# Softmax normalisation of the attention output divided between the Vector and Scalar engines, with the score-maximum turns of the batch loop re-spaced

A Trainium2 kernel in raw Bass, reviewed for correctness before it was run.

## The reference

~~~python
import numpy as np
import jax
import jax.numpy as jnp
def _softmax(x, axis=-1):
    return jax.nn.softmax(x, axis=axis)
def _gelu(x):
    return jax.nn.gelu(x, approximate=True)
def _silu(x):
    return jax.nn.silu(x)
def _sigmoid(x):
    return jax.nn.sigmoid(x)
def _layernorm(x, axis=-1, eps=1e-05):
    m = jnp.mean(x, axis=axis, keepdims=True)
    v = jnp.var(x, axis=axis, keepdims=True)
    return (x - m) / jnp.sqrt(v + eps)
def _scatter_add(tgt, idx, src, axis=0):
    return tgt.at[idx].add(src)
def _segment_sum(src, seg, n):
    return jax.ops.segment_sum(src, seg, n)
kernel_name = 'mk_flamingo_gated_d1_seqx_r8_6fd95e'
def setup_inputs(seed: int=0):
    np.random.seed(seed)
    _w = jnp.asarray
    def _rec_inputs():
        import jax
        import jax.numpy as jnp
        _rk = jax.random.key(seed)
        x = -0.0003929 + 0.9999 * jax.random.normal(jax.random.fold_in(_rk, 1), (32, 56, 256), jnp.float32)
        _lenS = 56 - jax.random.randint(jax.random.fold_in(_rk, 7), (32,), 0, max(1, 56 // 4) + 1, jnp.int32)
        _lenS2 = 1500 - jax.random.randint(jax.random.fold_in(_rk, 8), (32,), 0, max(1, 1500 // 4) + 1, jnp.int32)
        _ctx_1024P = jax.random.normal(jax.random.fold_in(_rk, 11), (32, 16, 128), jnp.float32)
        _ctx_1024c = jax.random.dirichlet(jax.random.fold_in(_rk, 511), 0.3 * jnp.ones((16,), jnp.float32), (32, 1500))
        _ctx_1024t = jnp.einsum('bsk,bkd->bsd', _ctx_1024c, _ctx_1024P)
        _ctx_1024t = _ctx_1024t * jax.lax.rsqrt(jnp.mean(jnp.square(_ctx_1024t)) + 1e-12) * 0.953939
        ctx_1024 = -0.000494167 + 1.00018 * (_ctx_1024t + 0.3 * jax.random.normal(jax.random.fold_in(_rk, 611), (32, 1500, 128), jnp.float32))
        _validS = jnp.arange(56)[None, :] < _lenS[:, None]
        _validS2 = jnp.arange(1500)[None, :] < _lenS2[:, None]
        _causal = jnp.tril(jnp.ones((56, 56), dtype=bool))
        mask_BxS2_bf1 = jnp.ones((32, 1500), dtype=bool)
        _g = jax.random.normal(jax.random.fold_in(_rk, 9001), (2, 1), jnp.float32)
        _g = jnp.sign(_g) * jnp.maximum(jnp.abs(_g), 1.0) + (_g == 0) * 1.0
        g_xattn = _g[0]
        g_ffn = _g[1]
        return (x, ctx_1024, mask_BxS2_bf1, g_xattn, g_ffn)
    x, ctx_1024, mask_BxS2_bf1, g_xattn, g_ffn = _rec_inputs()
    def _L0_xattn_setup():
        import jax, jax.numpy as jnp
        import numpy as np
        N_HEADS = 16
        N_KV_HEADS = 8
        HEAD_DIM = 128
        D_TEXT = 256
        D_VISION = 128
        GROUPS = N_HEADS // N_KV_HEADS
        key = jax.random.key(seed)
        ks = jax.random.split(key, 6)
        B, T_text, T_vis = (4, 256, 72)
        text_hidden = jax.random.normal(ks[0], (B, T_text, D_TEXT), dtype=jnp.float32)
        vision_tokens = jax.random.normal(ks[1], (B, T_vis, D_VISION), dtype=jnp.float32)
        vision_mask = jnp.ones((B, T_vis), dtype=bool)
        s = 0.02
        Wq = jax.random.normal(ks[2], (D_TEXT, N_HEADS * HEAD_DIM), dtype=jnp.float32) * s
        Wk = jax.random.normal(ks[3], (D_VISION, N_KV_HEADS * HEAD_DIM), dtype=jnp.float32) * s
        Wv = jax.random.normal(ks[4], (D_VISION, N_KV_HEADS * HEAD_DIM), dtype=jnp.float32) * s
        Wo = jax.random.normal(ks[5], (N_HEADS * HEAD_DIM, D_TEXT), dtype=jnp.float32) * s
        return {'text_hidden': text_hidden, 'vision_tokens': vision_tokens, 'vision_mask': vision_mask, 'Wq': Wq, 'Wk': Wk, 'Wv': Wv, 'Wo': Wo}
    _L0_xattn_all = _L0_xattn_setup()
    _L0_xattn_in = {k: v for k, v in _L0_xattn_all.items() if k in ('Wq', 'Wk', 'Wv', 'Wo')}
    del _L0_xattn_all
    def _L0_ffn_setup():
        import jax, jax.numpy as jnp
        import numpy as np
        E = 8
        K = 2
        DIM = 256
        INTER = 176
        N_SHARED = 2
        STD = 0.02
        key = jax.random.key(seed)
        ks = jax.random.split(key, 9)
        B, S = (2, 256)
        return {'x': jax.random.normal(ks[0], (B, S, DIM), dtype=jnp.float32), 'gate_w': jax.random.normal(ks[1], (E, DIM), dtype=jnp.float32) * STD, 'router_bias': jnp.zeros((E,), dtype=jnp.float32), 'W1': jax.random.normal(ks[2], (E, DIM, INTER), dtype=jnp.float32) * STD, 'W3': jax.random.normal(ks[3], (E, DIM, INTER), dtype=jnp.float32) * STD, 'W2': jax.random.normal(ks[4], (E, INTER, DIM), dtype=jnp.float32) * STD, 'sw1': jax.random.normal(ks[5], (N_SHARED * INTER, DIM), dtype=jnp.float32) * STD, 'sw3': jax.random.normal(ks[6], (N_SHARED * INTER, DIM), dtype=jnp.float32) * STD, 'sw2': jax.random.normal(ks[7], (DIM, N_SHARED * INTER), dtype=jnp.float32) * STD}
    _L0_ffn_all = _L0_ffn_setup()
    _L0_ffn_in = {k: v for k, v in _L0_ffn_all.items() if k in ('gate_w', 'router_bias', 'W1', 'W3', 'W2', 'sw1', 'sw3', 'sw2')}
    del _L0_ffn_all
    return {'x': x, 'ctx_1024': ctx_1024, 'mask_BxS2_bf1': mask_BxS2_bf1, 'g_xattn': g_xattn, 'g_ffn': g_ffn, 'L0_xattn_Wq': _L0_xattn_in['Wq'], 'L0_xattn_Wk': _L0_xattn_in['Wk'], 'L0_xattn_Wv': _L0_xattn_in['Wv'], 'L0_xattn_Wo': _L0_xattn_in['Wo'], 'L0_ffn_gate_w': _L0_ffn_in['gate_w'], 'L0_ffn_router_bias': _L0_ffn_in['router_bias'], 'L0_ffn_W1': _L0_ffn_in['W1'], 'L0_ffn_W3': _L0_ffn_in['W3'], 'L0_ffn_W2': _L0_ffn_in['W2'], 'L0_ffn_sw1': _L0_ffn_in['sw1'], 'L0_ffn_sw3': _L0_ffn_in['sw3'], 'L0_ffn_sw2': _L0_ffn_in['sw2']}
def reference(x, ctx_1024, mask_BxS2_bf1, g_xattn, g_ffn, L0_xattn_Wq, L0_xattn_Wk, L0_xattn_Wv, L0_xattn_Wo, L0_ffn_gate_w, L0_ffn_router_bias, L0_ffn_W1, L0_ffn_W3, L0_ffn_W2, L0_ffn_sw1, L0_ffn_sw3, L0_ffn_sw2):
    import jax
    import jax.numpy as jnp
    def _L0_xattn_ref(text_hidden, vision_tokens, vision_mask, Wq, Wk, Wv, Wo):
        import jax, jax.numpy as jnp
        import numpy as np
        N_HEADS = 16
        N_KV_HEADS = 8
        HEAD_DIM = 128
        D_TEXT = 256
        D_VISION = 128
        GROUPS = N_HEADS // N_KV_HEADS
        B, T_text, _ = text_hidden.shape
        T_vis = vision_tokens.shape[1]
        scale = jnp.float32(np.sqrt(HEAD_DIM))
        q = (text_hidden @ Wq).reshape(B, T_text, N_HEADS, HEAD_DIM).transpose(0, 2, 1, 3)
        k = (vision_tokens @ Wk).reshape(B, T_vis, N_KV_HEADS, HEAD_DIM).transpose(0, 2, 1, 3)
        v = (vision_tokens @ Wv).reshape(B, T_vis, N_KV_HEADS, HEAD_DIM).transpose(0, 2, 1, 3)
        k = jnp.repeat(k, GROUPS, axis=1)
        v = jnp.repeat(v, GROUPS, axis=1)
        scores = jnp.einsum('bhtd,bhsd->bhts', q, k) / scale
        mask = vision_mask[:, None, None, :]
        scores = jnp.where(mask, scores, -jnp.inf)
        attn = jax.nn.softmax(scores, axis=-1)
        attn = jnp.nan_to_num(attn, nan=0.0)
        out = jnp.einsum('bhts,bhsd->bhtd', attn, v)
        out = out.transpose(0, 2, 1, 3).reshape(B, T_text, N_HEADS * HEAD_DIM)
        return out @ Wo
    def _L0_ffn_ref(x, gate_w, router_bias, W1, W3, W2, sw1, sw3, sw2):
        import jax, jax.numpy as jnp
        import numpy as np
        E = 8
        K = 2
        DIM = 256
        INTER = 176
        N_SHARED = 2
        STD = 0.02
        B, S, D = x.shape
        X = x.reshape(-1, D)
        T = X.shape[0]
        logits = jnp.einsum('td,ed->te', X, gate_w)
        scores = jax.nn.sigmoid(logits)
        sel = scores + router_bias[None, :]
        _, idx = jax.lax.top_k(sel, K)
        w = jnp.take_along_axis(scores, idx, axis=1)
        w = w / jnp.clip(jnp.sum(w, axis=-1, keepdims=True), 1e-12)
        gate_full = jnp.zeros((T, E), dtype=w.dtype).at[jnp.arange(T)[:, None], idx].set(w)
        h1 = jnp.einsum('td,edh->eth', X, W1)
        h3 = jnp.einsum('td,edh->eth', X, W3)
        y = jnp.einsum('eth,ehd->etd', jax.nn.silu(h1) * h3, W2)
        out = jnp.einsum('etd,te->td', y, gate_full)
        shared = jnp.einsum('th,dh->td', jax.nn.silu(jnp.einsum('td,hd->th', X, sw1)) * jnp.einsum('td,hd->th', X, sw3), sw2)
        out = out + shared
        return out.reshape(B, S, D)
    x = x + jnp.tanh(g_xattn[0]) * _L0_xattn_ref(_layernorm(x, axis=-1), ctx_1024, mask_BxS2_bf1, L0_xattn_Wq, L0_xattn_Wk, L0_xattn_Wv, L0_xattn_Wo)
    x = x + jnp.tanh(g_ffn[0]) * _L0_ffn_ref(_layernorm(x, axis=-1), L0_ffn_gate_w, L0_ffn_router_bias, L0_ffn_W1, L0_ffn_W3, L0_ffn_W2, L0_ffn_sw1, L0_ffn_sw3, L0_ffn_sw2)
    return x
_drawn_inputs = setup_inputs
def setup_inputs(seed=0):
    import zlib
    import numpy as np
    out = dict(_drawn_inputs(seed))
    spreads = {'L0_ffn_router_bias': (0.0, 0.8)}
    factors = {'L0_xattn_Wq': 8.0,
     'L0_xattn_Wk': 8.0,
     'L0_ffn_gate_w': 7.545,
     'L0_ffn_W1': 6.131,
     'L0_ffn_W3': 6.076,
     'L0_ffn_W2': 6.059,
     'L0_ffn_sw1': 3.061,
     'L0_ffn_sw3': 3.027,
     'L0_ffn_sw2': 3.028}
    for name, (base, spread) in spreads.items():
        noise = np.random.default_rng([zlib.crc32(name.encode()), seed]).standard_normal(out[name].shape)
        drawn = base * np.exp(spread * noise) if base else spread * noise
        out[name] = jnp.asarray(drawn.astype(out[name].dtype))
    for name, factor in factors.items():
        out[name] = (out[name] * factor).astype(out[name].dtype)
    return out
~~~

## The kernel before

This version passed the check below.

Parts that the change does not touch are left out, as marked.

~~~python
from contextlib import ExitStack
import concourse.bass as bass
from concourse import mybir
F32, F16, BF16, U8 = mybir.dt.float32, mybir.dt.float16, mybir.dt.bfloat16, mybir.dt.uint8
ACT = mybir.ActivationFunctionType
ALU = mybir.AluOpType
AX = mybir.AxisListType
B, T, D = 32, 56, 256
S, DV = 1500, 128
H, KV, DH = 16, 8, 128
E, TOPK, INTER, NSH = 8, 2, 176, 352
NC = 12
SP = S // NC
Q = H * T
NQ = Q // 128
HALF = Q // 2
NSEG, SEG = 3, S // 3
GB = 8
G = B // GB
GT = GB * T
NT, TT = 4, GT // 4
KD = D // 128
HID = E * INTER + NSH
NH = -(-HID // 128)
HLAST = HID - (NH - 1) * 128
VC = DV + 1
CUT = 512 - 3 * VC
EPS = 1e-5
MASKED = -1e30
WS = 64.0
NS = 256.0
LOW = 32
NPB = 4
LAG = 3
SEG_SLOTS = [(), (2, 3), (0, 2), (0, 2), (0, 2), (0, 2), (0, 2, 3), (0, 2), (0, 2), (0, 2, 3), (0,), ()]
OUT_SLOTS, MAX_SLOT, ROW_SLOTS = ((4, 1), (5, 1)), (11, 0), ((11, 2), (11, 3))
KEY_STEPS = {(0, 0): ("ct", 0), (0, 2): ("mask", 0), (1, 2): ("ct", 1), (2, 2): ("mask", 1), (3, 2): ("ct", 2),
             (4, 2): ("mask", 2), (6, 2): ("c", 0)}
POOL_CT, POOL_C = 4, 7
N_SEG = NQ * NSEG
N_M, N_O = N_SEG + 1 + len(ROW_SLOTS), len(OUT_SLOTS)
FIRST = [("seg", j) for j in range(N_SEG)] + [("max", 0), ("row", 0), ("row", 1)]
TURNS_AROUND = [(1, 0), (0, 1)] + [(1, 1)] * 11 + [(0, 0)] * (-(-(E * INTER + NSH) // 128) - 13)
assert sum(a + b for a, b in TURNS_AROUND) == N_M
def turn_plan(has_next, has_last):
    plan, n = [[[] for _ in range(4)] for _ in range(NC)], 0
    for k in range(NC):
        for slot in SEG_SLOTS[k] if has_next else ():
            plan[k][slot].append(("seg", n))
            n += 1
    assert n == (N_SEG if has_next else 0)
    if has_next:
        plan[MAX_SLOT[0]][MAX_SLOT[1]].append(("max", 0))
        for j, (k, slot) in enumerate(ROW_SLOTS):
            plan[k][slot].append(("row", j))
# ... lines 56 to 59 left out
def build(nc, x, ctx, ctxT, mask, maskT, g_xattn, g_ffn, wqT, wkT, wvT, wo, gateT, rbias, w1, w3, w2, ident, pick,
          expand, before, low, out):
    with ExitStack() as stack:
        def sb(name, shape, dt):
            return stack.enter_context(nc.sbuf_tensor(name, shape, dt))
        def ps(name, shape, dt):
            return stack.enter_context(nc.psum_tensor(name, shape, dt))
        def sem(name):
            return stack.enter_context(nc.semaphore(name))
        sc_ps = [ps(f"sc_ps{i}", [128, 2, 512], F32) for i in range(2)]
        o_ps = ps("o_ps", [128, 2, 512], F32)
        a_ps = ps("a_ps", [128, 2, 512], F32)
        m_hl = [sb(f"m_{p}", [128, KD, H, 128], F16) for p in ("hi", "lo")]
# ... lines 73 to 89 left out
        q_st = sb("q_st", [128, 2, 2, Q], F16)
        c_f = sb("c_f", [128, NC, DV], F32)
        ct_f = sb("ct_f", [128, S], F32)
        mask_u8 = sb("mask_u8", [128, S], U8)
        keys = sb("keys", [128, 2, 2 * S + NC * (VC + DV)], F16)
        ct = [[keys[:, u, p * S:(p + 1) * S] for p in range(2)] for u in range(2)]
        cv = [keys[:, u, 2 * S:].rearrange("p (c n) -> p c n", c=NC) for u in range(2)]
# ... lines 97 to 109 left out
        max_hi = sb("max_hi", [64, 128], BF16)
        den = sb("den", [128, NQ], F32)
        rden = sb("rden", [128, NQ], F32)
        o_f = sb("o_f", [128, NQ, DV], F32)
        xg = sb("xg", [128, NT, D], F32)
        xn = sb("xn", [128, NT, D], F32)
        max_junk = [xn[:, 2 * a:2 * a + 2, :].rearrange("p t d -> p (t d)")[:, 0:SEG] for a in range(2)]
        xt_f = o_f[:, :, :].rearrange("p j d -> p (j d)").rearrange("p (k n) -> p k n", k=KD)
        xt_hl = [sb(f"xt_{p}", [128, KD, GT], F16) for p in ("hi", "lo")]
        x_next = p_f[:, :, :].rearrange("p u n -> p (u n)")[:, 0:NT * D].rearrange("p (t n) -> p t n", t=NT)
# ... lines 120 to 152 left out
        th_ready = sem("th_ready")
        gates_ready = sem("gates_ready")
        ctx_in = sem("ctx_in")
        staged = [sem(f"staged{u}") for u in range(2)]
        mask_ready = sem("mask_ready")
        ct_hi_ready = sem("ct_hi_ready")
        c_hi_ready = sem("c_hi_ready")
        split_done = sem("split_done")
        scored = sem("scored")
        shifted = sem("shifted")
        p_hi_ready = sem("p_hi_ready")
        p_f_ready = sem("p_f_ready")
        p_ready = sem("p_ready")
        summed = sem("summed")
        a_full = sem("a_full")
        a_used = sem("a_used")
        neg_ready = sem("neg_ready")
        o_ready = sem("o_ready")
        ot_hi = sem("ot_hi")
        dve_m = sem("dve_m")
        dve_o = sem("dve_o")
        x_next_in = sem("x_next_in")
        x_in = sem("x_in")
        ln_step = sem("ln_step")
        ln_sd = sem("ln_sd")
        ln_rstd = sem("ln_rstd")
        xn_ready = sem("xn_ready")
        xt_full = sem("xt_full")
        xt_hi_ready = sem("xt_hi_ready")
        xt_ready = sem("xt_ready")
        q_full = sem("q_full")
        q_hi_ready = sem("q_hi_ready")
        q_ready = sem("q_ready")
        proj_full = sem("proj_full")
        proj_copied = sem("proj_copied")
        proj_back = sem("proj_back")
        x2_ready = sem("x2_ready")
# ... lines 190 to 207 left out
        wq_f = room1[:, 0:H * D].rearrange("p (h n) -> p h n", h=H)
        wk_f = room1[:, H * D:H * D + KV * DV].rearrange("p (h n) -> p h n", h=KV)
        wo_f = room2[:, 0:H * D].rearrange("p (h n) -> p h n", h=H)
        wv_f = room2[:, H * D:H * D + KV * DV].rearrange("p (h n) -> p h n", h=KV)
        w1_f = room3[:, 0:KD * HID].rearrange("p (k n) -> p k n", k=KD)
        w3_f = room4[:, 0:KD * HID].rearrange("p (k n) -> p k n", k=KD)
        w2_f = room2[:, 0:NH * D].rearrange("p (t n) -> p t n", t=NH)
        banks = [sc_ps[0][:, 0, :], sc_ps[0][:, 1, :], sc_ps[1][:, 0, :], sc_ps[1][:, 1, :]]
        ROOT_AT, TURN_X_AT, LOGITS_AT, ROUTER_AT = 2, 7, 11, 14
        W1_AT, W3_AT, W2_AT = 24, 4, 10
        a_banks = [a_ps[:, 0, :], a_ps[:, 1, :]]
        ffn_bank = [o_ps[:, 1, :]]
        N_CONSTS = 9
        N_ZERO = 6
        N_MIX = 2 * H
# ... lines 223 to 229 left out
        def turns_before(g, i):
            return g * ((N_M + N_O) * GB) + (i * (N_M + N_O) + (N_M if isinstance(i, int) and i == 0 else N_M - N_O))
        STEPS_M = 2
        def ln_of(g, has_next):
# ... lines 234 to 251 left out
        def _(sp):
# ... lines 253 to 270 left out
            sp.dma_start(w2_f[0:HLAST, NH - 1, :], w2[(NH - 1) * 128:HID, :]).then_inc(w2_in, 16)
            def batch(g, i, u, v, first, last):
                b = g * GB + i
                sp.wait_ge(split_done, b * 2 + 1)
# ... lines 275 to 290 left out
        def _(pool):
# ... lines 292 to 299 left out
            for u in range(2):
                last = nc.gpsimd.memset(cv[u][:, :, DV:VC], 1.0)
            last.then_inc(zeroed, 1)
            pool.wait_ge(zeroed, N_ZERO)
# ... lines 304 to 306 left out
            def split_c(b, u):
                pool.wait_ge(c_hi_ready, b + 1)
                nc.gpsimd.tensor_tensor(cv[u][0:SP, :, VC:], c_f[0:SP, :, :], cv[u][0:SP, :, 0:DV], ALU.subtract
                                        ).then_inc(split_done, 1)
            def batch(g, i, u, v, first, last):
                b = g * GB + i
                for k in range(NC):
                    pool.wait_ge(p_f_ready, b * NC + k + 1)
                    nc.gpsimd.tensor_tensor(p_hl[0:SP, k % NPB, 1, :], p_f[0:SP, k % 2, :], p_hl[0:SP, k % NPB, 0, :],
                                            ALU.subtract).then_inc(p_ready, 1)
                    if not last and k == POOL_CT:
                        split_ct(b + 1, 1 - u)
                    if not last and k == POOL_C:
                        split_c(b + 1, 1 - u)
            run = body_loop(pool, batch)
# ... lines 322 to 326 left out
        def _(act):
# ... lines 328 to 331 left out
            def split_x(n, keep_f, to=xt_hl):
                for k in range(KD):
                    act.wait_ge(xt_full, n * KD + k + 1)
                    if keep_f:
                        nc.scalar.activation(xt_f[:, k, :], o_ps[:, k, 0:GT], ACT.Copy)
                    nc.scalar.activation(to[0][:, k, :], o_ps[:, k, 0:GT], ACT.Copy).then_inc(xt_hi_ready, 1)
            def split_ct(b, u, first, s):
                if s == 0:
                    act.wait_ge(ctx_in, b * 64 + 64)
                    if not first:
                        act.wait_ge(scored, b * NC - NC + 1)
                at = slice(s * SEG, (s + 1) * SEG)
                nc.scalar.activation(ct[u][0][:, at], ct_f[:, at], ACT.Copy).then_inc(ct_hi_ready, 1)
            def split_c(b, u, first):
                if not first:
                    act.wait_ge(summed, b * NC - NC)
                nc.scalar.activation(cv[u][0:SP, :, 0:DV], c_f[0:SP, :, :], ACT.Copy).then_inc(c_hi_ready, 1)
            def masks(b, u, s):
                if s == 0:
                    act.wait_ge(neg_ready, b + 1)
                if s == NSEG - 1:
                    nc.scalar.activation(mask_c[0:SP, u, :], mask_n[0:SP, :], ACT.Copy, scale=-MASKED, bias=MASKED)
                at = slice(s * SEG, (s + 1) * SEG)
                nc.scalar.activation(mask_b[:, at], mask_u8[:, at], ACT.Copy, scale=-MASKED, bias=MASKED
                                     ).then_inc(mask_ready, 1)
            def out_turn(b, j, turn, a):
                lo, hi = (0, 512) if j == 0 else (512, Q)
                act.wait_ge(a_full, turn)
                nc.scalar.activation(q_all[:, bass.ds(b[1], 1), 0, lo:hi].rearrange("p b q -> p (b q)"),
                                     a_ps[:, a, 0:hi - lo], ACT.Copy).then_inc(ot_hi, 1)
            def batch(g, i, u, v, first, last):
                b = g * GB + i
                plan = turn_plan(not last, not first)
                turn, base = [0], turns_before(g, i)
                def fill(k, slots):
                    for kind, j in sum([plan[k][slot] for slot in slots], []):
                        turn[0] += 1
                        if kind == "out":
                            out_turn((b, i - 1), j, base + turn[0], (turn[0] - 1) % 2)
                def next_keys(k, step):
                    kind, s = KEY_STEPS.get((k, step), ("", 0)) if not last else ("", 0)
                    if kind == "ct":
                        split_ct(b + 1, 1 - u, first, s)
                    elif kind == "mask":
                        masks(b + 1, 1 - u, s)
                    elif kind == "c":
                        split_c(b + 1, 1 - u, first)
                for k in range(NC):
                    if first and k == 3:
                        act.wait_ge(stored, g * 16 + 16)
                        act.dma_start(xg[0:TT, :, :], x[bass.ds(g * GT, GT), :].rearrange("(t p) n -> p t n", p=TT)
                                      ).then_inc(x_in, 16)
                    n = b * NC + k
                    fill(k, (0, 1))
                    next_keys(k, 0)
                    act.wait_ge(shifted, n + 1)
                    if not (first and k < NPB):
                        act.wait_ge(summed, n - NPB + 1)
                    scores = sc_ps[k % 2][0:SP, :, 0:HALF]
                    nc.scalar.activation(p_hl[0:SP, k % NPB, 0, :].rearrange("p (a n) -> p a n", a=2), scores,
                                         ACT.Exp).then_inc(p_hi_ready, 1)
                    next_keys(k, 1)
                    if not (first and k < 2):
                        act.wait_ge(p_ready, n - 1)
                    nc.scalar.activation(p_f[0:SP, k % 2, :].rearrange("p (a n) -> p a n", a=2), scores,
                                         ACT.Exp).then_inc(p_f_ready, 1)
                    fill(k, (2, 3))
                    next_keys(k, 2)
            def load_next(g):
                act.dma_start(x_next[0:TT, :, :], x[bass.ds(g * GT, GT), :].rearrange("(t p) n -> p t n", p=TT)
                              ).then_inc(x_next_in, 16)
            def queries(g, heads=range(H)):
                for h in heads:
                    act.wait_ge(q_full, g * H + h + 1)
                    nc.scalar.activation(q_all[:, :, 0, h * T:(h + 1) * T],
                                         banks[h % 4][:, 0:GT].rearrange("p (b t) -> p b t", b=GB), ACT.Copy,
                                         scale=1 / WS).then_inc(q_hi_ready, 1)
            def first_keys(b0):
                for s in range(NSEG):
                    split_ct(b0, 0, True, s)
                    masks(b0, 0, s)
                split_c(b0, 0, True)
            run = body_loop(act, batch)
            def group(g, has_next):
                run(g)
                b_last, ln_next, ln_own = g * GB + GB - 1, *ln_of(g, has_next)
                for j in range(N_O):
                    out_turn((b_last, GB - 1), j, (g + 1) * ((N_M + N_O) * GB) - N_O + j + 1, j)
                if has_next:
                    load_next(g + 1)
                    root(ln_next)
                    first_keys(g * GB + GB)
                for k in range(KD):
                    act.wait_ge(proj_full, g * KD + k + 1)
                    nc.scalar.activation(proj_t[:, k, :], banks[k][:, 0:GT], ACT.Copy).then_inc(proj_copied, 1)
                    if k == 0 and has_next:
                        split_x(ln_next, False, xt_next_hl)
                if has_next:
                    queries(g + 1, range(0, ROOT_AT))
                root(ln_own)
                if has_next:
                    queries(g + 1, range(ROOT_AT, TURN_X_AT))
                split_x(ln_own, True)
                if has_next:
                    queries(g + 1, range(TURN_X_AT, ROUTER_AT))
                act.wait_ge(logits_full, g + 1)
                nc.scalar.activation(r_exp[0:TT, :, :].rearrange("p t e -> p (t e)"), a_ps[0:TT, 0, 0:NT * E], ACT.Exp,
                                     scale=-1.0).then_inc(r_exp_ready, 1)
                if has_next:
                    queries(g + 1, range(ROUTER_AT, H))
                for j in range(NH):
                    act.wait_ge(h_full, g * NH + j + 1)
                    if j >= 2:
                        act.wait_ge(h_step, (g * NH + j - 2) * 3 + 1)
                    nc.scalar.activation(s_f[:, j % 2, :], sc_ps[j % 2][:, 0, 0:GT], ACT.Silu, scale=1 / WS
                                         ).then_inc(silu_ready, 1)
                act.wait_ge(y_ready, g * NT + NT + 1)
                act.dma_start(out[bass.ds(g * GT, GT), :].rearrange("(t p) n -> p t n", p=TT), xg[0:TT, :, :]
                              ).then_inc(stored, 16)
            def high_of_w(w, w_f):
                nc.scalar.activation(w, w_f, ACT.Copy, scale=WS).then_inc(w_hi, 1)
            load_next(0)
            root(0)
            for n in range(N_MIX):
                if n == W1_AT:
                    act.wait_ge(w1_in, 16)
                    high_of_w(w1_hl[0][:, :, 0:HID], w1_f)
                (hi, _), scale = mix_out(n)
                act.wait_ge(mix_made, n + 1)
                nc.scalar.activation(hi, mix_ps(n), ACT.Copy, scale=scale).then_inc(mix_hi, 1)
            act.wait_ge(consts_in, 16 * N_CONSTS)
            nc.scalar.activation(gates_th[:, :], gates_in[:, :], ACT.Tanh).then_inc(th_ready, 1)
# ... lines 464 to 478 left out
        def _(dve):
# ... lines 480 to 488 left out
            def carry_wait(column):
                nc.vector.tensor_copy(nothing[:, column:column + 1], nothing[:, 4:5])
            def layer_norm(n, src, meanwhile=lambda: None):
                for t in range(NT):
                    s = nc.vector.bn_stats(stats[0:TT, t, :], src[0:TT, t, :])
# ... lines 494 to 499 left out
                dve.wait_ge(ln_step, n * 3 + 2)
                nc.vector.tensor_scalar(var_eps[0:TT, :], mv[0:TT, :, 1], EPS, None, ALU.add).then_inc(ln_step, 1)
                meanwhile()
                dve.wait_ge(ln_sd, n + 1)
                nc.vector.reciprocal(rstd[0:TT, :], sd[0:TT, :]).then_inc(ln_rstd, 1)
                dve.wait_ge(ln_rstd, n + 1)
                for t in range(NT):
                    nc.vector.tensor_scalar(xn[0:TT, t, :], src[0:TT, t, :], mv[0:TT, t, 0:1], rstd[0:TT, t:t + 1],
                                            ALU.subtract, ALU.mult).then_inc(xn_ready, 1)
            def split_x(n, to=xt_hl):
                for k in range(KD):
                    dve.wait_ge(xt_hi_ready, n * KD + k + 1)
                    nc.vector.tensor_tensor(to[1][:, k, :], o_ps[:, k, 0:GT], to[0][:, k, :], ALU.subtract
                                            ).then_inc(xt_ready, 1)
            def queries(g, heads=range(H)):
                for h in heads:
                    dve.wait_ge(q_hi_ready, g * H + h + 1)
                    at = slice(h * T, (h + 1) * T)
                    nc.vector.scalar_tensor_tensor(q_all[:, :, 1, at],
                                                   banks[h % 4][:, 0:GT].rearrange("p (b t) -> p b t", b=GB), 1 / WS,
                                                   q_all[:, :, 0, at], ALU.mult, ALU.subtract).then_inc(q_ready, 1)
            def seg(b, n, turn, bank, a):
                s, j = n // NQ, n % NQ
# ... lines 523 to 527 left out
                nc.vector.tensor_tensor_reduce(max_junk[a], bank[:, 0:SEG], mask_b[:, s * SEG:(s + 1) * SEG],
                                               1.0, -3e38, ALU.add, ALU.max, maxes[:, j, s:s + 1]
                                               ).then_inc(a_used, 1)
                return j, s
            def negate(b, turn):
                dve.wait_ge(a_used, turn)
                nc.vector.tensor_reduce(neg_max[:, :], maxes[:, :, :], AX.X, ALU.max, negate=True).then_inc(dve_m, 1)
                dve.wait_ge(dve_m, m_of(b) + 1)
                for at in (0, LOW):
                    s = nc.vector.tensor_scalar(neg_pad[:, at:at + NQ], neg_max[:, :], 1e28, None, ALU.min)
                s.then_inc(neg_ready, 1)
            def row(b, u, j, turn, bank):
                lo, hi = (0, 512) if j == 0 else (512, Q)
                dve.wait_ge(a_full, turn)
                nc.vector.tensor_copy(shift_b[:, u, lo:hi], bank[:, 0:hi - lo]).then_inc(a_used, 1)
            def shift(b, turn, bank):
                dve.wait_ge(a_full, turn)
                nc.vector.tensor_copy(max_hi[:, :], bank[0:64, 0:128]).then_inc(dve_m, 1)
                dve.wait_ge(dve_m, m_of(b) + 2)
                nc.vector.scalar_tensor_tensor(shift_m[0:64, :], max_hi[:, :], low_rows[:, 0:1], bank[0:64, 0:128],
                                               ALU.mult, ALU.add).then_inc(a_used, 1)
            def normalise(b):
                dve.wait_ge(summed, b * NC + NC)
                six = o_ps[:, 0:2, 0:3 * VC].rearrange("p a (j n) -> p a j n", j=3)
                one = [o_ps[:, 0, 3 * VC:], o_ps[:, 1, 3 * VC:3 * VC + VC - CUT]]
                nc.vector.tensor_scalar(den[:, 0:6].rearrange("p (a j) -> p a j", a=2), six[:, :, :, DV], 1e-30, None,
                                        ALU.max)
                nc.vector.tensor_scalar(den[:, 6:7], one[1][:, DV - CUT:VC - CUT], 1e-30, None, ALU.max).then_inc(dve_o, 1)
                dve.wait_ge(dve_o, b * 2 + 1)
                nc.vector.reciprocal(rden[:, :], den[:, :]).then_inc(dve_o, 1)
                dve.wait_ge(dve_o, b * 2 + 2)
                for a in range(2):
                    nc.vector.tensor_tensor(o_f[:, 3 * a:3 * a + 3, :], six[:, a, :, 0:DV],
                                            rden[:, 3 * a:3 * a + 3].unsqueeze(2).broadcast_to([128, 3, DV]), ALU.mult)
                nc.vector.tensor_scalar(o_f[:, 6, 0:CUT], one[0], rden[:, 6:7], None, ALU.mult)
                nc.vector.tensor_scalar(o_f[:, 6, CUT:DV], one[1][:, 0:DV - CUT], rden[:, 6:7], None, ALU.mult
                                        ).then_inc(o_ready, 1)
            def out_turn(b, i, j, a):
                lo, hi = (0, 512) if j == 0 else (512, Q)
                dve.wait_ge(ot_hi, b * N_O + j + 1)
                nc.vector.tensor_tensor(q_all[:, bass.ds(i, 1), 1, lo:hi].rearrange("p b q -> p (b q)"),
                                        a_ps[:, a, 0:hi - lo],
                                        q_all[:, bass.ds(i, 1), 0, lo:hi].rearrange("p b q -> p (b q)"),
                                        ALU.subtract).then_inc(a_used, 1)
            def add_shift(b, k, u, turns):
                dve.wait_ge(scored, b * NC + k + 2)
                if k == 0:
                    dve.wait_ge(a_used, turns)
                halves = sc_ps[k % 2][0:SP, :, 0:HALF]
                nc.vector.scalar_tensor_tensor(halves, halves, mask_c[0:SP, u, k:k + 1],
                                               shift_b[0:SP, u, :].rearrange("p (a n) -> p a n", a=2),
                                               ALU.add, ALU.add).then_inc(shifted, 1)
            def take(kind, j, g, i, u, base, n, places):
                b, turn, a, bank = g * GB + i, base + n, (n - 1) % 2, places[(n - 1) % len(places)]
                if kind == "seg":
                    seg(b + 1, j, turn, bank, a)
                    if j == N_SEG - 1:
                        negate(b + 1, turn)
                elif kind == "max":
                    shift(b + 1, turn, bank)
                elif kind == "row":
                    row(b + 1, 1 - u, j, turn, bank)
                elif kind == "out":
                    out_turn(b - 1, i - 1, j, a)
            def batch(g, i, u, v, first, last):
                b = g * GB + i
                plan = turn_plan(not last, not first)
                turn, base = 0, turns_before(g, i)
                for k in range(NC):
                    for slot in range(4):
                        if slot == 1:
                            if k == LAG - 1 and not first:
                                normalise(b - 1)
                            add_shift(b, k, u, base)
                        for kind, j in plan[k][slot]:
# ... lines 603 to 605 left out
            def group(g, has_next):
                run(g)
                b_last, ln_next, ln_own = g * GB + GB - 1, *ln_of(g, has_next)
                normalise(b_last)
                for j in range(N_O):
                    out_turn(b_last, GB - 1, j, j)
                if has_next:
                    dve.wait_ge(x_next_in, g * 16 + 32)
# ... lines 614 to 617 left out
                for t in range(NT):
                    nc.vector.scalar_tensor_tensor(xg[0:TT, t, :], banks[2 + t // 2][0:TT, (t % 2) * D:(t % 2 + 1) * D],
                                                   gates[0:TT, 0:1],
                                                   xg[0:TT, t, :], ALU.mult, ALU.add).then_inc(x2_ready, 1)
                dve.wait_ge(x2_ready, g * NT + NT)
                if has_next:
# ... lines 624 to 635 left out
                dve.wait_ge(r_exp_ready, g + 1)
                step(nc.vector.tensor_scalar(r_one[0:TT, :, :], r_exp[0:TT, :, :], 1.0, None, ALU.add), 1)
                step(nc.vector.reciprocal(score[0:TT, :, :], r_one[0:TT, :, :]), 2)
                step(nc.vector.tensor_tensor(sel[0:TT, :, :], score[0:TT, :, :],
                                             bias_sb[0:TT, :].unsqueeze(1).broadcast_to([TT, NT, E]), ALU.add), 3)
                for t in range(NT):
                    other = sel[0:TT, t, :].unsqueeze(1).broadcast_to([TT, E, E])
# ... lines 643 to 667 left out
                nc.vector.scalar_tensor_tensor(g_t[0:64, :], g_hi[:, :], low_rows[:, 0:1], a_ps[0:64, 0, 0:GT],
                                               ALU.mult, ALU.add).then_inc(g_ready, 1)
                next_turn0, taken = (g + 1) * ((N_M + N_O) * GB), [0]
                def turns(number):
# ... lines 672 to 674 left out
                for j in range(NH):
# ... lines 676 to 684 left out
                    nc.vector.scalar_tensor_tensor(v_f[:, 1, :], v_f[:, 0, :], 1 / WS, o_ps[:, 0, 0:GT],
                                                   ALU.mult, ALU.mult).then_inc(h_step, 1)
                    dve.wait_ge(h_step, n * 3 + 2)
                    nc.vector.tensor_copy(h_hl[:, j % 2, 0, 0:GT], v_f[:, 1, :]).then_inc(h_step, 1)
# ... lines 689 to 693 left out
                for t in range(NT):
                    acc = a_ps[0:TT, t // 2, (t % 2) * D:(t % 2 + 1) * D]
                    nc.vector.scalar_tensor_tensor(xg[0:TT, t, :], acc, gates[0:TT, 1:2], xg[0:TT, t, :],
                                                   ALU.mult, ALU.add).then_inc(y_ready, 1)
            def low_of_w(n, w, w_f, hi):
                dve.wait_ge(w_hi, n)
                nc.vector.scalar_tensor_tensor(w, w_f, WS, hi, ALU.mult, ALU.subtract).then_inc(w_ready, 1)
            dve.wait_ge(x_next_in, 16)
            layer_norm(0, x_next)
# ... lines 703 to 712 left out
            dve.wait_ge(th_ready, 1)
            nc.vector.tensor_scalar(gates[:, 0:1], gates_th[:, 0:1], 1 / NS, None, ALU.mult).then_inc(gates_ready, 1)
            nc.vector.tensor_scalar(gates[:, 1:2], gates_th[:, 1:2], 1 / WS, None, ALU.mult).then_inc(gates_ready, 1)
            queries(0, range(0, W3_AT))
            low_of_w(2, w3_hl[1][:, :, 0:HID], w3_f, w3_hl[0][:, :, 0:HID])
# ... lines 718 to 726 left out
        def _(pe):
            def product(outs, lhs, rhs, first=True, last=True, **kw):
                mm = None
                for n, (a, c) in enumerate(((0, 0), (0, 1), (1, 0))):
                    mm = nc.tensor.matmul(outs, lhs[a], rhs[c], start=first and n == 0, stop=last and n == 2, **kw)
                return mm
            pe.sem_inc(scored, 1)
# ... lines 734 to 748 left out
            def transpose_x(n):
                pe.wait_ge(xn_ready, n * NT + NT)
                for k in range(KD):
                    for t in range(NT):
                        mm = nc.tensor.transpose(o_ps[:, k, t * TT:(t + 1) * TT], xn[0:TT, t, k * 128:(k + 1) * 128],
                                                 id_sb[0:TT, 0:TT])
                    mm.then_inc(xt_full, 1)
# ... lines 756 to 763 left out
            def take(kind, j, g, i, u, v, base, n, places=a_banks, start=False):
                b, bank = g * GB + i, places[(n - 1) % len(places)]
                if kind == "row" and j == 0:
                    pe.wait_ge(a_used, base + (n - 1))
                elif not start or n > len(places):
                    pe.wait_ge(a_used, base + (n - len(places)))
                if kind == "seg":
                    s, t = j // NQ, j % NQ
                    if t == 0:
                        pe.wait_ge(ct_hi_ready, (b + 1) * NSEG + s + 1)
                    if j == 0:
                        pe.wait_ge(staged[1 - u], (v + u + 1) * 16)
                    mm = nc.tensor.matmul(bank[:, 0:SEG], q_st[:, 1 - u, 0, t * 128:(t + 1) * 128],
                                          ct[1 - u][0][:, s * SEG:(s + 1) * SEG], start=True, stop=True)
                elif kind == "row":
                    for t in (range(0, 4) if j == 0 else range(4, NQ)):
                        mm = nc.tensor.matmul(bank[:, (t % 4) * 128:(t % 4 + 1) * 128], pick_sb[:, t, :],
                                              shift_m[:, :], start=True, stop=True)
                elif kind == "max":
                    pe.wait_ge(neg_ready, b + 3)
                    mm = nc.tensor.transpose(bank[:, 0:128], neg_pad[:, :], id_sb[:, :])
                else:
                    if j == 0:
                        pe.wait_ge(o_ready, b)
                    for t in (range(0, 4) if j == 0 else range(4, NQ)):
                        mm = nc.tensor.transpose(bank[:, (t % 4) * 128:(t % 4 + 1) * 128], o_f[:, t, :], id_sb[:, :])
                mm.then_inc(a_full, 1)
            def scores(b, k, u, v, first, slot0):
                n = b * NC + k
                if not (first and k < 2):
                    pe.wait_ge(p_f_ready, n - 1)
                if k == 0:
                    pe.wait_ge(split_done, b * 2 + 2)
                keys_k = slice(k * SP, (k + 1) * SP)
                for n_pass, (kp, qp) in enumerate(((0, 0), (0, 1), (1, 0))):
                    for a in range(2):
                        mm = nc.tensor.matmul(sc_ps[k % 2][0:SP, a, 0:HALF], ct[u][kp][:, keys_k],
                                              q_st[:, u, qp, a * HALF:(a + 1) * HALF], start=n_pass == 0, stop=n_pass == 2)
                    if n_pass == 0:
                        slot0()
                mm.then_inc(scored, 1)
            def weighted(b, k, u, first, slot2):
                pe.wait_ge(p_ready, b * NC + k + 1)
                if k == 0:
                    pe.wait_ge(split_done, b * 2 + 3)
                    if not first:
                        pe.wait_ge(o_ready, b)
                hi, lo = p_hl[0:SP, k % NPB, 0, :], p_hl[0:SP, k % NPB, 1, :]
                for t in range(NQ):
                    q = slice(t * 128, (t + 1) * 128)
                    pieces = [(t // 3, (t % 3) * VC, 0, VC)] if t < 6 else [(0, 3 * VC, 0, CUT), (1, 3 * VC, CUT, VC)]
                    for n, (p, c, w) in enumerate(((hi, 0, VC), (hi, VC, DV), (lo, 0, VC))):
                        for bank, at, c0, c1 in pieces:
                            c1 = min(c1, w)
                            mm = nc.tensor.matmul(o_ps[:, bank, at:at + c1 - c0], p[:, q],
                                                  cv[u][0:SP, k, c + c0:c + c1],
                                                  start=k == 0 and t in (0, 3) and n == 0,
                                                  stop=k == NC - 1 and n == 2, skip_group_check=True)
                    if t == 3:
                        slot2()
                mm.then_inc(summed, 1)
            def batch(g, i, u, v, first, last):
                b = g * GB + i
                plan = turn_plan(not last, not first)
                base = turns_before(g, i)
                before = [0]
# ... lines 830 to 833 left out
                for k in range(NC):
                    if first and k == 1:
                        pe.wait_ge(y_ready, g * NT + 1)
                    if k == LAG - 1 and not first:
                        weighted(b - 1, NC - 1, 1 - u, False, lambda: None)
                    scores(b, k, u, v, first, lambda: fill(k, 0))
                    fill(k, 1)
                    if k >= LAG:
                        weighted(b, k - LAG, u, first, lambda: fill(k, 2))
                    elif k < LAG - 1 and not first:
                        weighted(b - 1, NC - LAG + k, 1 - u, False, lambda: fill(k, 2))
                    else:
                        fill(k, 2)
                    fill(k, 3)
            run = body_loop(pe, batch)
            def group(g, has_next):
                run(g)
                b_last, ln_next, ln_own = g * GB + GB - 1, *ln_of(g, has_next)
                next_turn0 = (g + 1) * ((N_M + N_O) * GB)
                for k in range(NC - LAG, NC):
                    weighted(b_last, k, 1, False, lambda: None)
                for j in range(N_O):
                    take("out", j, g, GB, 0, 0, next_turn0 - N_O, j + 1)
                pe.wait_ge(a_used, next_turn0)
                for k in range(KD):
# ... lines 859 to 862 left out
                    mm.then_inc(proj_full, 1)
                    if k == 0 and has_next:
                        transpose_x(ln_next)
                for k in range(KD):
# ... lines 867 to 943 left out
def kernel(x, ctx_1024, mask_BxS2_bf1, g_xattn, g_ffn, L0_xattn_Wq, L0_xattn_Wk, L0_xattn_Wv, L0_xattn_Wo,
# ... lines 945 to 987 left out
    aps = {n: nc.dram_tensor(f"in_{n}", a.shape, mb.dt.from_np(a.dtype), kind="ExternalInput").ap()
           for n, a in arrays.items()}
    out = nc.dram_tensor("out", (B * T, D), F32, kind="ExternalOutput").ap()
# ... lines 991 to 994 left out
~~~

## The change

The Vector engine did the whole division of the attention output by its denominators, a long step before the next chunk's shift. The change gives the half of `o_ps` in bank 0 to the Scalar engine as scaled copies, while the Vector engine keeps the denominators, the reciprocal and bank 1, so the two engines work on different PSUM banks at once. A new semaphore `o_act` tells the tensor engine when the Scalar half is finished. `SEG_SLOTS` moves some maximum turns from the chunks around the normalisation to later chunks, where there is slack.

~~~diff
--- before.py
+++ after.py
@@ -31,9 +31,9 @@
 NS = 256.0
 LOW = 32
 NPB = 4
 LAG = 3
-SEG_SLOTS = [(), (2, 3), (0, 2), (0, 2), (0, 2), (0, 2), (0, 2, 3), (0, 2), (0, 2), (0, 2, 3), (0,), ()]
+SEG_SLOTS = [(), (2, 3), (0, 2), (3,), (0, 3), (0, 2), (0, 2, 3), (0, 2), (0, 2, 3), (0, 2, 3), (0,), ()]
 OUT_SLOTS, MAX_SLOT, ROW_SLOTS = ((4, 1), (5, 1)), (11, 0), ((11, 2), (11, 3))
 KEY_STEPS = {(0, 0): ("ct", 0), (0, 2): ("mask", 0), (1, 2): ("ct", 1), (2, 2): ("mask", 1), (3, 2): ("ct", 2),
              (4, 2): ("mask", 2), (6, 2): ("c", 0)}
 POOL_CT, POOL_C = 4, 7
@@ -167,8 +167,9 @@
         a_full = sem("a_full")
         a_used = sem("a_used")
         neg_ready = sem("neg_ready")
         o_ready = sem("o_ready")
+        o_act = sem("o_act")
         ot_hi = sem("ot_hi")
         dve_m = sem("dve_m")
         dve_o = sem("dve_o")
         x_next_in = sem("x_next_in")
@@ -358,8 +359,15 @@
                 lo, hi = (0, 512) if j == 0 else (512, Q)
                 act.wait_ge(a_full, turn)
                 nc.scalar.activation(q_all[:, bass.ds(b[1], 1), 0, lo:hi].rearrange("p b q -> p (b q)"),
                                      a_ps[:, a, 0:hi - lo], ACT.Copy).then_inc(ot_hi, 1)
+            def normalise(b):
+                act.wait_ge(dve_o, b * 2 + 2)
+                for t in range(3):
+                    nc.scalar.activation(o_f[:, t, :], o_ps[:, 0, t * VC:t * VC + DV], ACT.Copy,
+                                             scale=rden[:, t:t + 1])
+                s = nc.scalar.activation(o_f[:, 6, 0:CUT], o_ps[:, 0, 3 * VC:], ACT.Copy, scale=rden[:, 6:7])
+                s.then_inc(o_act, 1)
             def batch(g, i, u, v, first, last):
                 b = g * GB + i
                 plan = turn_plan(not last, not first)
                 turn, base = [0], turns_before(g, i)
@@ -381,8 +389,10 @@
                         act.wait_ge(stored, g * 16 + 16)
                         act.dma_start(xg[0:TT, :, :], x[bass.ds(g * GT, GT), :].rearrange("(t p) n -> p t n", p=TT)
                                       ).then_inc(x_in, 16)
                     n = b * NC + k
+                    if k == LAG - 1 and not first:
+                        normalise(b - 1)
                     fill(k, (0, 1))
                     next_keys(k, 0)
                     act.wait_ge(shifted, n + 1)
                     if not (first and k < NPB):
@@ -414,8 +424,9 @@
             run = body_loop(act, batch)
             def group(g, has_next):
                 run(g)
                 b_last, ln_next, ln_own = g * GB + GB - 1, *ln_of(g, has_next)
+                normalise(b_last)
                 for j in range(N_O):
                     out_turn((b_last, GB - 1), j, (g + 1) * ((N_M + N_O) * GB) - N_O + j + 1, j)
                 if has_next:
                     load_next(g + 1)
@@ -548,20 +559,18 @@
                                                ALU.mult, ALU.add).then_inc(a_used, 1)
             def normalise(b):
                 dve.wait_ge(summed, b * NC + NC)
                 six = o_ps[:, 0:2, 0:3 * VC].rearrange("p a (j n) -> p a j n", j=3)
-                one = [o_ps[:, 0, 3 * VC:], o_ps[:, 1, 3 * VC:3 * VC + VC - CUT]]
+                seventh = o_ps[:, 1, 3 * VC:3 * VC + VC - CUT]
                 nc.vector.tensor_scalar(den[:, 0:6].rearrange("p (a j) -> p a j", a=2), six[:, :, :, DV], 1e-30, None,
                                         ALU.max)
-                nc.vector.tensor_scalar(den[:, 6:7], one[1][:, DV - CUT:VC - CUT], 1e-30, None, ALU.max).then_inc(dve_o, 1)
+                nc.vector.tensor_scalar(den[:, 6:7], seventh[:, DV - CUT:VC - CUT], 1e-30, None, ALU.max).then_inc(dve_o, 1)
                 dve.wait_ge(dve_o, b * 2 + 1)
                 nc.vector.reciprocal(rden[:, :], den[:, :]).then_inc(dve_o, 1)
                 dve.wait_ge(dve_o, b * 2 + 2)
-                for a in range(2):
-                    nc.vector.tensor_tensor(o_f[:, 3 * a:3 * a + 3, :], six[:, a, :, 0:DV],
-                                            rden[:, 3 * a:3 * a + 3].unsqueeze(2).broadcast_to([128, 3, DV]), ALU.mult)
-                nc.vector.tensor_scalar(o_f[:, 6, 0:CUT], one[0], rden[:, 6:7], None, ALU.mult)
-                nc.vector.tensor_scalar(o_f[:, 6, CUT:DV], one[1][:, 0:DV - CUT], rden[:, 6:7], None, ALU.mult
+                nc.vector.tensor_tensor(o_f[:, 3:6, :], six[:, 1, :, 0:DV],
+                                        rden[:, 3:6].unsqueeze(2).broadcast_to([128, 3, DV]), ALU.mult)
+                nc.vector.tensor_scalar(o_f[:, 6, CUT:DV], seventh[:, 0:DV - CUT], rden[:, 6:7], None, ALU.mult
                                         ).then_inc(o_ready, 1)
             def out_turn(b, i, j, a):
                 lo, hi = (0, 512) if j == 0 else (512, Q)
                 dve.wait_ge(ot_hi, b * N_O + j + 1)
@@ -784,8 +793,9 @@
                     mm = nc.tensor.transpose(bank[:, 0:128], neg_pad[:, :], id_sb[:, :])
                 else:
                     if j == 0:
                         pe.wait_ge(o_ready, b)
+                        pe.wait_ge(o_act, b)
                     for t in (range(0, 4) if j == 0 else range(4, NQ)):
                         mm = nc.tensor.transpose(bank[:, (t % 4) * 128:(t % 4 + 1) * 128], o_f[:, t, :], id_sb[:, :])
                 mm.then_inc(a_full, 1)
             def scores(b, k, u, v, first, slot0):
@@ -807,8 +817,9 @@
                 if k == 0:
                     pe.wait_ge(split_done, b * 2 + 3)
                     if not first:
                         pe.wait_ge(o_ready, b)
+                        pe.wait_ge(o_act, b)
                 hi, lo = p_hl[0:SP, k % NPB, 0, :], p_hl[0:SP, k % NPB, 1, :]
                 for t in range(NQ):
                     q = slice(t * 128, (t + 1) * 128)
                     pieces = [(t // 3, (t % 3) * VC, 0, VC)] if t < 6 else [(0, 3 * VC, 0, CUT), (1, 3 * VC, CUT, VC)]
~~~

## The check

The check is the build for the chip, then a run in the instruction-level simulator with its race detector on. The run must end, and the outputs must be finite and agree with the reference within bounds. The ways it can end:

A. it passes
B. a data race: two accesses to the same memory (SBUF, PSUM or DRAM) that nothing orders, a PSUM bank conflict among them
C. a semaphore race: a wait that different increments can meet, or an increment or clear that is not ordered with a wait and can change what the wait sees
D. deadlock or hang: instructions wait on each other for ever, whether the build finds the cycle, the simulator stops, or the run times out
E. NaN or inf turns up in an output or on the way
F. wrong values: finite, but they differ from the reference by more than the check allows
G. a read of memory that was never written or still holds another tile's data, or an access out of bounds
H. the build refuses the kernel: no space, an operand or instruction that the hardware rules do not allow, or a check of the builder such as low-precision accumulation
I. the chip stops the program with an error

## The review, before the run

**PSUM `o_ps`, the riskiest point.** The PSUM page of the Trainium skill says any two engines on one bank and quadrant collide, even when both only read. The Vector engine reads both banks for `den`, then raises `dve_o` to `b*2+1`, and to `b*2+2` with the reciprocal. The Scalar engine starts behind `act.wait_ge(dve_o, b * 2 + 2)` and reads only `o_ps[:, 0, ...]`. After that point the Vector engine reads only `six[:, 1, ...]` and `seventh`, both in bank 1.

The Scalar engine does not wait on `summed` itself. The Vector engine did so before raising `dve_o`, so the tensor engine's writes are ordered transitively.

The next writer is `weighted(b, 0)`, which now waits for both `o_ready` and `o_act` at `b`. A group's first batch skips those waits. However, the group tail runs `take("out", j, g, GB, ...)`, whose `b` is `(g+1)*GB`. It therefore waits for the last normalisation on both engines before `transpose_x` reuses `o_ps`.

**`o_f`.** The Scalar engine writes rows 0 to 2 and `[6, 0:125]`. The Vector engine writes rows 3 to 5 and `[6, 125:128]`. These are disjoint and cover all seven rows.
- The transposes read `o_f` after both waits.
- For reuse, the Scalar engine passed `a_full` for both earlier out turns before it writes again.
- `xt_f` shares this memory. The Scalar engine waits for `logits_full` before the next group, so the router's reads are over.

**`rden`.** The next reciprocal must follow the Scalar reads of `rden`. The chain is `o_act`, then `weighted(b+1, 0)`, then `summed`, then the Vector wait. At a group boundary the out turn supplies the `o_act` link.

**Semaphore counts.** `o_act` rises once per batch: in batches with `not first` for `b-1`, and once at the group tail. After `normalise(b-1)` it is exactly `b`, the value waited for. Only the Scalar engine raises it and only the Vector engine raises `dve_o`, so no wait can be met by a foreign increment.

**Indices.** `VC` = 129 and `CUT` = 512 − 387 = 125. The slice `o_ps[:, 0, 387:512]` has 125 columns and matches `o_f[:, 6, 0:CUT]`. The slice `seventh` has 4 columns: 3 of data, with the denominator at index 3.

**Turn plan.** The new slots hold 2+2+1+2+2+3+2+3+3+1 = 21 turns, equal to `N_SEG`. The out turns move from 8 and 11 to 7 and 10. All three engines derive the bank from the same count, so the parity change is consistent. The whole batch stays at 24 or 26 turns, both even.

Segment 1 now begins at chunk 5, after its keys (1,2) and mask (2,2). Segment 2 begins at chunk 8, after (3,2) and (4,2). The last segment stays at (10,0), before the maximum at (11,0).

**Deadlock.** At chunk 2 the Scalar engine blocks on `dve_o` before its exponentials.
- The Vector engine first needs segment turn 3, which depends on `a_used` of turn 1, the mask from chunk 0 and `p_f_ready` of chunk 0.
- It then needs `summed` from `weighted(b-1, 11)`, whose inputs were made in the previous batch.
- Nothing there needs the Scalar engine's chunk 2.
- Out turn 7 needs turn 5 used. That turn follows `weighted(b, 0)` and so the Scalar normalisation, which lies two chunks earlier in its program.
- At the group tail the Scalar engine normalises before its out turns.

**Operands and numerics.** A copy with a per-partition fp32 `scale` is an ordinary activation; the ScalarE page of the skill allows pointer scales and computes in fp32. The product is the same as before. The operand is `[128, 1]` in SBUF, and the input is in PSUM.

**Least trusted place.** The handover on `dve_o` to the Scalar engine deserves the least trust, because it carries the PSUM read order, the `rden` data and the chunk 2 dependency all at once. Each of these closes above.

Chances: A 89%, B 4%, C 1%, D 2%, E 0.5%, F 1%, G 0.5%, H 1.5%, I 0.5%.

Forecast: A

## The result

The version passed the check.

## An earlier try

An earlier version of this change failed with a data race:

~~~text
PsumBankConflict: PSUM bank conflict (core 0): Activation READ(o_ps) and the earlier DVE READ(o_ps) both use PSUM bank 4, partitions 0-31, and nothing orders them: the earlier instruction is DVE instruction #251 and engine Activation is only synchronized with DVE instructions through #249. Two engines may not access one 2048-byte PSUM bank within the same 32-partition quadrant at the same time, reads included and whether or not their bytes overlap (here partitions 0-127 on DVE and 0-127 on Activation): the bank is one single-ported RAM per partition and the hardware does not arbitrate. On trn2 the NEFF runs to completion and NRT reports TRAINIUM_NC_ERROR_TYPE_PSUM_COLLISION (NRT_EXEC_COMPLETED_WITH_ERR, code 1004), a colliding read can return corrupted data and a colliding Activation or DVE write is mostly dropped; measured for every pairing of a PE write, an Activation read or write and a DVE read or write in one block, clean across quadrants and across banks. Order the two with a semaphore wait, or put them on different banks. (neuron-cc's scheduler fences such pairs, in a pass concourse does not run; Tile serializes the accesses to each PSUM bank.)
[cut]
~~~

From that version to this one:

~~~diff
--- before.py
+++ after.py
@@ -357,20 +357,21 @@
                                      ).then_inc(mask_ready, 1)
             def out_turn(b, j, turn, a):
                 lo, hi = (0, 512) if j == 0 else (512, Q)
                 act.wait_ge(a_full, turn)
                 nc.scalar.activation(q_all[:, bass.ds(b[1], 1), 0, lo:hi].rearrange("p b q -> p (b q)"),
                                      a_ps[:, a, 0:hi - lo], ACT.Copy).then_inc(ot_hi, 1)
             def normalise(b):
                 act.wait_ge(dve_o, b * 2 + 2)
                 for t in range(3):
-                    s = nc.scalar.activation(o_f[:, t, :], o_ps[:, 0, t * VC:t * VC + DV], ACT.Copy,
+                    nc.scalar.activation(o_f[:, t, :], o_ps[:, 0, t * VC:t * VC + DV], ACT.Copy,
                                              scale=rden[:, t:t + 1])
+                s = nc.scalar.activation(o_f[:, 6, 0:CUT], o_ps[:, 0, 3 * VC:], ACT.Copy, scale=rden[:, 6:7])
                 s.then_inc(o_act, 1)
             def batch(g, i, u, v, first, last):
                 b = g * GB + i
                 plan = turn_plan(not last, not first)
                 turn, base = [0], turns_before(g, i)
                 def fill(k, slots):
                     for kind, j in sum([plan[k][slot] for slot in slots], []):
                         turn[0] += 1
                         if kind == "out":
@@ -553,29 +554,28 @@
             def shift(b, turn, bank):
                 dve.wait_ge(a_full, turn)
                 nc.vector.tensor_copy(max_hi[:, :], bank[0:64, 0:128]).then_inc(dve_m, 1)
                 dve.wait_ge(dve_m, m_of(b) + 2)
                 nc.vector.scalar_tensor_tensor(shift_m[0:64, :], max_hi[:, :], low_rows[:, 0:1], bank[0:64, 0:128],
                                                ALU.mult, ALU.add).then_inc(a_used, 1)
             def normalise(b):
                 dve.wait_ge(summed, b * NC + NC)
                 six = o_ps[:, 0:2, 0:3 * VC].rearrange("p a (j n) -> p a j n", j=3)
-                one = [o_ps[:, 0, 3 * VC:], o_ps[:, 1, 3 * VC:3 * VC + VC - CUT]]
+                seventh = o_ps[:, 1, 3 * VC:3 * VC + VC - CUT]
                 nc.vector.tensor_scalar(den[:, 0:6].rearrange("p (a j) -> p a j", a=2), six[:, :, :, DV], 1e-30, None,
                                         ALU.max)
-                nc.vector.tensor_scalar(den[:, 6:7], one[1][:, DV - CUT:VC - CUT], 1e-30, None, ALU.max).then_inc(dve_o, 1)
+                nc.vector.tensor_scalar(den[:, 6:7], seventh[:, DV - CUT:VC - CUT], 1e-30, None, ALU.max).then_inc(dve_o, 1)
                 dve.wait_ge(dve_o, b * 2 + 1)
                 nc.vector.reciprocal(rden[:, :], den[:, :]).then_inc(dve_o, 1)
                 dve.wait_ge(dve_o, b * 2 + 2)
                 nc.vector.tensor_tensor(o_f[:, 3:6, :], six[:, 1, :, 0:DV],
                                         rden[:, 3:6].unsqueeze(2).broadcast_to([128, 3, DV]), ALU.mult)
-                nc.vector.tensor_scalar(o_f[:, 6, 0:CUT], one[0], rden[:, 6:7], None, ALU.mult)
-                nc.vector.tensor_scalar(o_f[:, 6, CUT:DV], one[1][:, 0:DV - CUT], rden[:, 6:7], None, ALU.mult
+                nc.vector.tensor_scalar(o_f[:, 6, CUT:DV], seventh[:, 0:DV - CUT], rden[:, 6:7], None, ALU.mult
                                         ).then_inc(o_ready, 1)
             def out_turn(b, i, j, a):
                 lo, hi = (0, 512) if j == 0 else (512, Q)
                 dve.wait_ge(ot_hi, b * N_O + j + 1)
                 nc.vector.tensor_tensor(q_all[:, bass.ds(i, 1), 1, lo:hi].rearrange("p b q -> p (b q)"),
                                         a_ps[:, a, 0:hi - lo],
                                         q_all[:, bass.ds(i, 1), 0, lo:hi].rearrange("p b q -> p (b q)"),
                                         ALU.subtract).then_inc(a_used, 1)
             def add_shift(b, k, u, turns):
~~~

## Which parts matter

Each of these was run through the same check:

- the change without its part at lines 788 to 811 (from `for t in (range(0, 4) if j == 0 else range(4, NQ)):`) of the kernel before: failed with a data race ("PsumBankConflict: PSUM bank conflict (core 0): PE WRITE(o_ps) and the earlier Activation READ(o_ps) both use PSUM bank 4, partitions 0-31, and nothing orders them: the earlier instruction is Activation instruction #108 and engine PE is only synchronized with Activation instructions through #103. Two engines may not access one 2048-byte PSUM bank within the same 32-partition quadrant at the same time, reads included and whether or not their bytes overlap (here partitions 0-127 on Activation and 0-127 on PE): the bank is one single-ported RAM per partition")

## Why

**Handover of bank 0 from DVE to ACT.** The two engines now divide `o_ps`, and the denominators still need both banks. DVE reads `six[:, :, :, DV]` and the seventh denominator, raises `dve_o`, runs the reciprocal and raises it again. ACT starts behind `act.wait_ge(dve_o, b * 2 + 2)`, so every DVE instruction up to and including the reciprocal is ordered before ACT's first read.

What DVE does after that point is concurrent with ACT. It must therefore stay off bank 0, and it does: only `six[:, 1, :, 0:DV]` and `seventh` remain, both in bank 1.

The earlier try shows how narrow this is. DVE still ran `nc.vector.tensor_scalar(o_f[:, 6, 0:CUT], one[0], rden[:, 6:7], None, ALU.mult)` after the reciprocal, and `one[0]` was `o_ps[:, 0, 3 * VC:]`. The tool reported an ACT read against DVE instruction #251, with ACT synchronized only through #249, in bank 4. That fits: the reciprocal, then the bank 1 multiply, then the stray bank 0 multiply. The four banks of `sc_ps` come first, so `o_ps` would begin at bank 4.

The columns differed (within 0 to 385 for ACT, 387 to 511 for DVE) and both were reads, which did not help. The present version moves the stray multiply to ACT and raises `o_act` after it.

**Handover of bank 0 from ACT to PE.** `weighted(b, 0)` starts a new accumulation in bank 0. `o_ready` now covers only DVE's half, so PE needs `pe.wait_ge(o_act, b)` as well. The run without both `o_act` waits failed with a PE write against an earlier ACT read in bank 4, PE being synchronized through ACT instruction #103 while the reader was #108.

The reason can be counted in the code. `weighted(b, 0)` runs at chunk 3. By then PE has waited for `p_f_ready` of chunk 1, which ACT raised before its chunk 2 normalisation, and for `p_ready` of chunk 0, which Pool raised after ACT's `p_f_ready` of chunk 0. Neither wait covers the normalisation.

The two waits were removed together, so the run does not separate them. By the code, inside a batch the wait in `weighted` comes before the out turn of chunk 4. At the group tail only the wait in `take` stands before the out transposes read ACT's part of `o_f`; `transpose_x` comes later, also behind `pe.wait_ge(a_used, next_turn0)`, which follows ACT's out turns and so its normalisation. There `b` is `(g+1)*GB`, and ACT has raised `o_act` exactly that often: seven times in the batches of each group and once in its tail.

**`rden` and `o_f`.** The next reciprocal follows `summed`, which follows PE's `o_act` wait, so ACT's scale reads are over. ACT writes rows 0 to 2 and columns 0 to 124 of row 6; DVE writes rows 3 to 5 and columns 125 to 127. That covers `o_f` without overlap. ACT passed `a_full` for both earlier out turns before it writes again.

**Progress.** In program order ACT's chunk 2 wait comes before its chunk 2 exponentials. DVE's `normalise(b - 1)` needs `weighted(b-1, 11)`, which PE issues before `scores(b, 2)`. Its inputs come from the previous batch. Where there is a next batch, DVE first takes segment turn 3, which PE issues inside `scores(b, 2)` and which needs ACT only through chunk 0. Neither needs ACT's chunk 2, so no cycle closes there.

**Turn spacing.** The new `SEG_SLOTS` still holds 2+2+1+2+2+3+2+3+3+1 = 21 turns. ACT, DVE and PE take the bank parity from the same count, so moving the out turns from 8 and 11 to 7 and 10 in the middle batches of a group is consistent. Whether the spacing helps speed is not run. The old spacing with the new division of work is not run either.

## On a chip

The pass covers ordering and values in the simulator, not speed and not the exact result of a scaled ACT Copy on silicon, for which nothing is shown. The PSUM page of the Trainium skill says that read-against-read collisions in one bank and quadrant are real errors on trn2, so the reason for the bank division holds on a chip too; no chip run is shown.

## The review in hindsight

The forecast was right. The step that decided it split DVE's work at the reciprocal and asked what is left running beside ACT: "After that point the Vector engine reads only `six[:, 1, ...]` and `seventh`, both in bank 1." That is exactly the property the earlier try lacked.

The second deciding step was that "The next writer is `weighted(b, 0)`, which now waits for both `o_ready` and `o_act` at `b`", together with following the skipped waits of a group's first batch back to the out turn at the tail. The run without the `o_act` waits confirms that PE must be ordered after ACT's reads of bank 0; it does not test the tail by itself. One slip had no effect: the review gives every batch 24 or 26 turns, but the last batch of a group has only its 2 out turns, which is even as well.

## What to carry to other kernels

When one engine's PSUM reads are divided between two engines, list every instruction that the first engine issues after the semaphore that releases the second, and check the bank of each one; disjoint columns of one bank still conflict within a quadrant, reads included. Then go to the next writer of each bank, and to the reader of the shared output, and check that each is ordered after both engines, because the old "done" semaphore now covers only part of the work. Check that wait separately where a loop's first trip skips it.
